# A change to a kernel

A Trainium2 kernel in Tile for eight cores. Each change is traced through the code before it is run; then its result is given, and at the end why.

## The inputs

From the reference program:

~~~python
kernel_name = 'mk_xattn_ffn_d1_seqx_r4_8b2873'
~~~

The reference program's inputs, by name, type and shape, before any split over the cores:

~~~text
x: bfloat16 [32, 128, 256]
ctx_768: bfloat16 [32, 128, 192]
L0_xattn_Wq: bfloat16 [256, 256]
L0_xattn_bq: bfloat16 [256]
L0_xattn_Wk: bfloat16 [192, 256]
L0_xattn_bk: bfloat16 [256]
L0_xattn_Wv: bfloat16 [192, 256]
L0_xattn_bv: bfloat16 [256]
L0_xattn_Wo: bfloat16 [256, 256]
L0_xattn_bo: bfloat16 [256]
L0_ffn_clip_x: bfloat16 [1]
L0_ffn_clip_down: bfloat16 [1]
L0_ffn_w_gate: bfloat16 [704, 256]
L0_ffn_w_up: bfloat16 [704, 256]
L0_ffn_w_down: bfloat16 [256, 704]
~~~

## The kernel

This version passes the check below. Lines that stand in the diff are not repeated here, as marked.

~~~python
import numpy as np
import concourse.tile as tile
from concourse import bass, mybir
F32 = mybir.dt.float32
BF16 = mybir.dt.bfloat16
I8 = mybir.dt.int8
# ... lines 7 to 303 stand in the diff
                eng.dma_start(out=out[4 * r : 4 * r + 4].rearrange("b q c -> q b c"), in_=every[:, r, :, :])
~~~

## The check

Each version is built for the chip and then run in the instruction-level simulator with its race detector on. The run must end, and the outputs must be finite and agree with the reference within bounds. A version can fail by a data race, a semaphore race, a deadlock, NaN or inf, wrong values, a read of memory that it has not written, or a refusal by the build. The simulator fills memory that was never written with NaN and refuses most reads of bytes that still belong to an earlier tile. Tile gives a tile its slot at its first write; tiles of one tag take their slots in the order in which the code first writes them, while other ready work may be reordered; a deadlock over slots is found when the kernel is built.

## Change 1, to the kernel above

~~~diff
--- before.py
+++ after.py
@@ -7,297 +7,504 @@
 AF = mybir.ActivationFunctionType
 OP = mybir.AluOpType
 AX = mybir.AxisListType
+ET = mybir.EngineType
 GROUPS = [list(range(8))]
 B, T, C, CK, H, D, I = 4, 128, 256, 192, 16, 16, 704
 NT = B * T
+IR = I // 8
+HR = C // 8
+ITILES = [(t, 128) for t in range(5)] + [(5, 64)]
 MAGIC = 12582912.0
 EPS = 1e-5
-ITILES = [(t, 128) for t in range(5)] + [(5, 64)]
 def input_shard_spec():
     ax = ("core_a", "core_b", "hbm")
-    return {"x": (ax, None, None), "ctx_768": (ax, None, None)}
+    return {
+        "x": (ax, None, None),
+        "ctx_768": (ax, None, None),
+        "L0_ffn_w_gate": (ax, None),
+        "L0_ffn_w_up": (ax, None),
+        "L0_ffn_w_down": (ax, None),
+    }
 def kernel(tc, ins, outs):
     nc = tc.nc
     out = outs[0]
     from contextlib import ExitStack
-    es = ExitStack()
-    with es:
+    V, A, P, PE = nc.vector, nc.scalar, nc.gpsimd, nc.tensor
+    with ExitStack() as es:
         cst = es.enter_context(tc.sbuf_pool(name="cst", bufs=1))
         sb = es.enter_context(tc.sbuf_pool(name="sb", bufs=1))
         wk = es.enter_context(tc.sbuf_pool(name="wk", bufs=3))
-        xt = cst.tile([128, B, C], BF16, name="xt")
-        ct = cst.tile([128, B, CK], BF16, name="ct")
+        es.enter_context(tc.manual_schedule(engines={ET.PE, ET.Activation, ET.DVE, ET.Pool, ET.SP}))
+        xt = [cst.tile([128, 2, C], BF16, name=f"xt{h}") for h in range(2)]
+        ct = [cst.tile([128, 2, CK], BF16, name=f"ct{h}") for h in range(2)]
         wq = cst.tile([128, 2, C], BF16, name="wq")
-        wk_a = cst.tile([128, C], BF16, name="wk_a")
-        wk_b = cst.tile([64, C], BF16, name="wk_b")
-        wv_a = cst.tile([128, C], BF16, name="wv_a")
-        wv_b = cst.tile([64, C], BF16, name="wv_b")
+        bq = cst.tile([1, C], BF16, name="bq")
+        wk_ = cst.tile([97, 2, C], BF16, name="wk_")
+        wv_ = cst.tile([97, 2, C], BF16, name="wv_")
         wo = cst.tile([128, 2, C], BF16, name="wo")
-        bo_bc = cst.tile([128, C], BF16, name="bo_bc")
-        bcol = cst.tile([128, 3, 2], BF16, name="bcol")
+        bo = cst.tile([1, C], BF16, name="bo")
         clips = cst.tile([1, 2], BF16, name="clips")
-        wg = cst.tile([128, 6, C], BF16, name="wg")
-        wu = cst.tile([128, 6, C], BF16, name="wu")
-        wd = cst.tile([128, 2, I], BF16, name="wd")
-        nc.sync.dma_start(out=xt[:], in_=ins["x"].rearrange("b q c -> q b c"))
-        nc.scalar.dma_start(out=ct[:], in_=ins["ctx_768"].rearrange("b q c -> q b c"))
+        wgu = cst.tile([IR, 2, C], BF16, name="wgu")
+        wd = cst.tile([HR, I], BF16, name="wd")
+        A.dma_start(out=ct[0][:], in_=ins["ctx_768"][0:2].rearrange("b q c -> q b c"))
+        nc.sync.dma_start(out=xt[0][:], in_=ins["x"][0:2].rearrange("b q c -> q b c"))
+        A.dma_start(out=wk_[0:96, :, :], in_=ins["L0_xattn_Wk"].rearrange("(t p) n -> p t n", p=96))
+        nc.sync.dma_start(out=wk_[96:97, 1, :], in_=ins["L0_xattn_bk"][None, :])
         nc.sync.dma_start(out=wq[:], in_=ins["L0_xattn_Wq"].rearrange("(t p) n -> p t n", p=128))
-        nc.scalar.dma_start(out=wk_a[:], in_=ins["L0_xattn_Wk"][0:128, :])
-        nc.sync.dma_start(out=wk_b[:], in_=ins["L0_xattn_Wk"][128:192, :])
-        for j, n in enumerate(("bq", "bk", "bv")):
-            nc.gpsimd.dma_start(out=bcol[:, j, :], in_=ins["L0_xattn_" + n].rearrange("(t p) -> p t", p=128))
-        nc.sync.dma_start(out=wv_a[:], in_=ins["L0_xattn_Wv"][0:128, :])
-        nc.sync.dma_start(out=wv_b[:], in_=ins["L0_xattn_Wv"][128:192, :])
+        nc.sync.dma_start(out=bq[:], in_=ins["L0_xattn_bq"][None, :])
+        nc.sync.dma_start(out=wv_[0:96, :, :], in_=ins["L0_xattn_Wv"].rearrange("(t p) n -> p t n", p=96))
+        nc.sync.dma_start(out=wv_[96:97, 1, :], in_=ins["L0_xattn_bv"][None, :])
+        nc.sync.dma_start(out=ct[1][:], in_=ins["ctx_768"][2:4].rearrange("b q c -> q b c"))
+        nc.sync.dma_start(out=xt[1][:], in_=ins["x"][2:4].rearrange("b q c -> q b c"))
         nc.sync.dma_start(out=wo[:], in_=ins["L0_xattn_Wo"].rearrange("(t p) n -> p t n", p=128))
-        nc.sync.dma_start(out=bo_bc[:], in_=ins["L0_xattn_bo"][:].partition_broadcast(128))
-        nc.sync.dma_start(out=clips[:, 0:1], in_=ins["L0_ffn_clip_x"][None, :])
-        nc.sync.dma_start(out=clips[:, 1:2], in_=ins["L0_ffn_clip_down"][None, :])
-        for w, n in ((wg, "gate"), (wu, "up")):
-            nc.sync.dma_start(out=w[:, 0:5, :], in_=ins["L0_ffn_w_" + n][0:640, :].rearrange("(t p) c -> p t c", p=128))
-            nc.sync.dma_start(out=w[0:64, 5, :], in_=ins["L0_ffn_w_" + n][640:704, :])
-        nc.sync.dma_start(out=wd[:], in_=ins["L0_ffn_w_down"].rearrange("(t p) i -> p t i", p=128))
+        nc.sync.dma_start(out=bo[:], in_=ins["L0_xattn_bo"][None, :])
+        A.preload_act_table_set("natural_log_exp_and_others")
         ident = cst.tile([128, 128], BF16, name="ident")
         identf = cst.tile([128, 128], F32, name="identf")
         mask = cst.tile([128, 2], F32, name="mask")
-        ones_row = cst.tile([1, 128], F32, name="ones_row")
+        warm = cst.tile([128, 512], BF16, name="warm")
         eps_t = cst.tile([128, 1], F32, name="eps_t")
-        mk = np.zeros((128, 2), np.float32)
-        mk[:, 0] = (np.arange(128) % 32) < 16
-        mk[:, 1] = 1 - mk[:, 0]
-        nc.sync.dma_start(out=mask[:], in_=nc.inline_tensor(mk, name="headmask")[:])
-        nc.sync.dma_start(out=identf[:], in_=nc.inline_tensor(np.eye(128, dtype=np.float32), name="eye")[:])
-        nc.vector.tensor_copy(ident[:], identf[:])
-        nc.vector.memset(ones_row[:], 1.0)
-        nc.vector.memset(eps_t[:], EPS)
-        ksc = cst.tile([1, 2], F32, name="ksc")
-        nc.scalar.activation(ksc[:], clips[:], AF.Exp, scale=-1.0)
-        nc.vector.tensor_scalar(ksc[:], ksc[:], 127.0, 127.0, OP.mult, OP.add)
-        nc.vector.reciprocal(ksc[:], ksc[:])
-        qb = cst.tile([128, 2], F32, name="qb")
-        kb = cst.tile([128, 2, 2], F32, name="kb")
-        vb = cst.tile([128, 2], F32, name="vb")
-        nc.vector.tensor_scalar(qb[:], bcol[:, 0, :], 0.25, None, OP.mult)
-        for par in range(2):
-            nc.vector.tensor_scalar(kb[:, :, par], bcol[:, 1, :], mask[:, par : par + 1], None, OP.mult)
-        nc.vector.tensor_copy(vb[:], bcol[:, 2, :])
-        def rstd_of(rs, mv):
-            nc.scalar.activation(rs, mv, AF.Ln, bias=eps_t[:])
-            nc.scalar.activation(rs, rs, AF.Exp, scale=-0.5)
+        ones_b = cst.tile([1, 256], BF16, name="ones_b")
+        cT = sb.tile([97, 2, NT], BF16, name="cT")
+        Va = sb.tile([128, B, H, D + 1], BF16, name="Va")
+        P.memset(ident[:], 0.0)
+        P.affine_select(ident[:], ident[:], [[-1, 128]], OP.not_equal, 1.0, 0, 1)
+        V.memset(warm[:], 0.0)
+        V.memset(cT[96:97, :, :], 1.0)
+        V.memset(eps_t[:], EPS)
+        V.memset(ones_b[:], 1.0)
+        V.tensor_reduce(
+            mask[:], ident[:].rearrange("p (g a e) -> p a g e", g=4, a=2), AX.XY, OP.add
+        )
+        P.memset(Va[:, :, :, D : D + 1], 1.0)
+        P.dma_start(out=wgu[:, 0, :], in_=ins["L0_ffn_w_gate"][:, :])
+        P.dma_start(out=wgu[:, 1, :], in_=ins["L0_ffn_w_up"][:, :])
+        P.dma_start(out=wd[:], in_=ins["L0_ffn_w_down"][:, :])
+        P.dma_start(out=clips[:, 0:1], in_=ins["L0_ffn_clip_x"][None, :])
+        P.dma_start(out=clips[:, 1:2], in_=ins["L0_ffn_clip_down"][None, :])
+        P.tensor_copy(identf[:], ident[:])
         xn = sb.tile([128, B, C], BF16, name="xn")
         xnT = sb.tile([128, 2, NT], BF16, name="xnT")
-        cT_a = sb.tile([128, NT], BF16, name="cT_a")
-        cT_b = sb.tile([64, NT], BF16, name="cT_b")
         QT = sb.tile([128, 2, NT], BF16, name="QT")
         Km = sb.tile([128, 2, 2, NT], BF16, name="Km")
-        Va = sb.tile([128, B, H, D + 1], BF16, name="Va")
-        nc.gpsimd.memset(Va[:, :, :, D : D + 1], 1.0)
         st1 = sb.tile([128, B, 6], F32, name="st1")
         mv1 = sb.tile([128, B, 2], F32, name="mv1")
         rs1 = sb.tile([128, B], F32, name="rs1")
-        for b in range(B):
-            nc.vector.bn_stats(st1[:, b, :], xt[:, b, :])
-            nc.vector.bn_aggr(mv1[:, b, :], st1[:, b, :])
-        rstd_of(rs1[:], mv1[:, :, 1])
-        for b in range(B):
-            nc.vector.tensor_scalar(xn[:, b, :], xt[:, b, :], mv1[:, b, 0:1], rs1[:, b : b + 1], OP.subtract, OP.mult)
-        with tc.psum_pool(name="ps0", bufs=1) as ps0:
-            cps = ps0.tile([128, 2, NT], BF16, name="cps")
-            for b in range(B):
-                nc.tensor.transpose(cps[:, 0, b * T : (b + 1) * T], ct[:, b, 0:128], ident[:])
-                nc.tensor.transpose(cps[0:64, 1, b * T : (b + 1) * T], ct[:, b, 128:192], ident[:])
-            nc.vector.tensor_copy(cT_a[:], cps[:, 0, :])
-            nc.vector.tensor_copy(cT_b[:], cps[0:64, 1, :])
-            xps = ps0.tile([128, 2, NT], BF16, name="xps")
-            for b in range(B):
-                for t in range(2):
-                    nc.tensor.transpose(xps[:, t, b * T : (b + 1) * T], xn[:, b, t * 128 : (t + 1) * 128], ident[:])
-            nc.vector.tensor_copy(xnT[:], xps[:])
-            for t in range(2):
-                kp = ps0.tile([128, NT], F32, name="kp", bufs=2)
-                cs = slice(t * 128, (t + 1) * 128)
-                nc.tensor.matmul(kp[:], lhsT=wk_a[:, cs], rhs=cT_a[:], start=True, stop=False)
-                nc.tensor.matmul(kp[:], lhsT=wk_b[:, cs], rhs=cT_b[:], start=False, stop=True)
-                for par in range(2):
-                    nc.scalar.activation(Km[:, t, par, :], kp[:], AF.Identity, bias=kb[:, t, par : par + 1], scale=mask[:, par : par + 1])
-            for t in range(2):
-                qp = ps0.tile([128, NT], F32, name="qp", bufs=2)
-                cs = slice(t * 128, (t + 1) * 128)
-                for kt in range(2):
-                    nc.tensor.matmul(qp[:], lhsT=wq[:, kt, cs], rhs=xnT[:, kt, :], start=kt == 0, stop=kt == 1)
-                nc.scalar.activation(QT[:, t, :], qp[:], AF.Identity, bias=qb[:, t : t + 1], scale=0.25)
-            for g in range(2):
-                vp = ps0.tile([128, 2, C], F32, name="vp", bufs=2)
-                for bb in range(2):
-                    b = 2 * g + bb
-                    ts = slice(b * T, (b + 1) * T)
-                    nc.tensor.matmul(vp[:, bb, :], lhsT=cT_a[:, ts], rhs=wv_a[:], start=True, stop=False)
-                    nc.tensor.matmul(vp[:, bb, :], lhsT=cT_b[:, ts], rhs=wv_b[:], start=False, stop=True)
-                nc.vector.tensor_copy(
-                    Va[:, 2 * g : 2 * g + 2, :, 0:D], vp[:].rearrange("p b (h d) -> p b h d", d=D)
-                )
-        wgq = sb.tile([128, 6, C], BF16, name="wgq")
-        wuq = sb.tile([128, 6, C], BF16, name="wuq")
-        wdq = sb.tile([128, 2, I], BF16, name="wdq")
-        am_w = sb.tile([128, 14], F32, name="am_w")
-        inv_w = sb.tile([128, 14], F32, name="inv_w")
-        sc_w = sb.tile([128, 14], F32, name="sc_w")
-        nc.vector.memset(am_w[:], 1.0)
-        for w, o in ((wg, 0), (wu, 6)):
-            nc.vector.tensor_reduce(am_w[:, o : o + 5], w[:, 0:5, :], AX.X, OP.max, apply_absolute_value=True)
-            nc.vector.tensor_reduce(am_w[0:64, o + 5 : o + 6], w[0:64, 5, :], AX.X, OP.max, apply_absolute_value=True)
-        nc.vector.tensor_reduce(am_w[:, 12:14], wd[:], AX.X, OP.max, apply_absolute_value=True)
-        nc.vector.tensor_scalar(sc_w[:], am_w[:], 1.0 / 127.0, None, OP.mult)
-        nc.vector.reciprocal(inv_w[:], sc_w[:])
-        for w, q, o, tl in (
-            (wg, wgq, 0, [(t, n, C) for t, n in ITILES]),
-            (wu, wuq, 6, [(t, n, C) for t, n in ITILES]),
-            (wd, wdq, 12, [(0, 128, I), (1, 128, I)]),
-        ):
-            for t, n, f in tl:
-                tmp = wk.tile([128, I], F32, name="wtmp")
-                nc.gpsimd.tensor_scalar(tmp[0:n, 0:f], w[0:n, t, :], inv_w[0:n, o + t : o + t + 1], MAGIC, OP.mult, OP.add)
-                s2 = 1.0 if o < 12 else sc_w[0:n, o + t : o + t + 1]
-                nc.gpsimd.tensor_scalar(q[0:n, t, :], tmp[0:n, 0:f], -MAGIC, s2, OP.add, OP.mult)
-        wgT = sb.tile([128, 2, I], BF16, name="wgT")
-        wuT = sb.tile([128, 2, I], BF16, name="wuT")
-        wdT = sb.tile([128, 6, C], BF16, name="wdT")
-        def transpose_weights(pool):
-            for q, qT in ((wgq, wgT), (wuq, wuT)):
-                for ct2 in range(2):
-                    p = pool.tile([128, I], BF16, name="wps")
-                    for t, n in ITILES:
-                        nc.tensor.transpose(p[:, t * 128 : t * 128 + n], q[0:n, t, ct2 * 128 : (ct2 + 1) * 128], ident[0:n, 0:n])
-                    nc.scalar.copy(qT[:, ct2, :], p[:])
-            for t, n in ITILES:
-                p = pool.tile([128, C], BF16, name="wps")
-                for ht in range(2):
-                    nc.tensor.transpose(p[0:n, ht * 128 : (ht + 1) * 128], wdq[:, ht, t * 128 : t * 128 + n], ident[:])
-                nc.scalar.copy(wdT[0:n, t, :], p[0:n, :])
+        nb1 = sb.tile([128, B], F32, name="nb1")
+        def rstd_of(rs, mv):
+            A.activation(rs, mv, AF.Ln, bias=eps_t[:])
+            A.activation(rs, rs, AF.Exp, scale=-0.5)
         x1 = sb.tile([128, B, C], F32, name="x1")
         xn2 = sb.tile([128, B, C], F32, name="xn2")
-        amx = sb.tile([128, B], F32, name="amx")
+        amx = sb.tile([128, B + 1], F32, name="amx")
+        wdq = sb.tile([HR, I], BF16, name="wdq")
+        msg = sb.tile([128, 4, IR], BF16, name="msg")
+        msgd = sb.tile([128, 6, HR], BF16, name="msgd")
+        ev = sb.tile([128, 4, 8, IR], BF16, name="ev")
+        evd = sb.tile([128, 8, 6, HR], BF16, name="evd")
+        P.memset(msgd[:], 0.0)
+        krow = cst.tile([1, 2, 128], F32, name="krow")
         with tc.psum_pool(name="psA", bufs=1) as psA:
-            for b in range(B):
-                ts = slice(b * T, (b + 1) * T)
-                O = psA.tile([128, H, D + 1], F32, name="O", tag="misc", bufs=2)
-                for r in range(4):
-                    rs_ = slice(32 * r, 32 * r + 32)
-                    S = psA.tile([128, 4, T], F32, name="S", bufs=3)
-                    for t in range(2):
-                        nc.tensor.matmul(S[:, 2 * t : 2 * t + 2, :], lhsT=QT[rs_, t, ts], rhs=Km[rs_, t, :, ts], start=True, stop=True)
-                    m = wk.tile([128, 4], BF16, name="m", bufs=4)
-                    nc.vector.tensor_reduce(m[:], S[:], AX.X, OP.max, negate=True)
-                    ST = psA.tile([128, 4, T], F32, name="ST", bufs=3)
-                    for t in range(2):
-                        for par in range(2):
-                            nc.tensor.matmul(
-                                ST[:, 2 * t + par, :], lhsT=Km[rs_, t, par, ts], rhs=QT[rs_, t, ts],
-                                start=(t + par == 0), stop=False, skip_group_check=True,
-                            )
-                    for j in range(4):
-                        nc.tensor.matmul(
-                            ST[:, j, :], lhsT=m[:, j : j + 1].to_broadcast([128, 128]), rhs=ident[:],
-                            start=False, stop=True, skip_group_check=True,
-                        )
-                    PT = wk.tile([128, 4, T], BF16, name="PT", bufs=4)
-                    nc.scalar.activation(PT[:], ST[:], AF.Exp)
-                    for j in range(4):
-                        h = 8 * (j // 2) + 2 * r + (j % 2)
-                        nc.tensor.matmul(O[:, h, :], lhsT=PT[:, j, :], rhs=Va[:, b, h, :], start=True, stop=True)
+            def ps(shape, dt, name, tag, bufs):
+                return psA.tile(shape, dt, name=name, tag=tag, bufs=bufs)
+            misc = lambda shape, dt, name: ps(shape, dt, name, "misc", 3)
+            def warm_up(n, tag="ST", bufs=2):
+                w = ps([128, 512], F32, "warmp", tag, bufs)
+                for _ in range(n):
+                    PE.matmul(w[:], lhsT=warm[:, 0:128], rhs=warm[:], start=True, stop=True)
+            def ctx_T(h):
+                p = misc([96, 2, 2 * T], BF16, "cps")
+                for bb in range(2):
+                    for kt in range(2):
+                        PE.transpose(p[:, kt, bb * T : (bb + 1) * T], ct[h][:, bb, kt * 96 : (kt + 1) * 96], ident[:])
+                A.copy(cT[0:96, :, h * 256 : (h + 1) * 256], p[:])
+            def k_mm(h):
+                p = misc([128, 2, 2 * T], F32, "kps")
+                hs = slice(h * 256, (h + 1) * 256)
+                for t in range(2):
+                    cs = slice(t * 128, (t + 1) * 128)
+                    PE.matmul(p[:, t, :], lhsT=wk_[0:96, 0, cs], rhs=cT[0:96, 0, hs], start=True, stop=False)
+                    PE.matmul(p[:, t, :], lhsT=wk_[:, 1, cs], rhs=cT[:, 1, hs], start=False, stop=True)
+                return p
+            def k_evac(h, p, t, par, act):
+                o = Km[:, t, par, h * 256 : (h + 1) * 256]
+                if act:
+                    A.activation(o, p[:, t, :], AF.Copy, scale=mask[:, par : par + 1])
+                else:
+                    V.tensor_scalar(o, p[:, t, :], mask[:, par : par + 1], None, OP.mult)
+            def v_mm(h):
+                p = misc([128, 2, C], F32, "vps")
+                for bb in range(2):
+                    ts = slice((2 * h + bb) * T, (2 * h + bb + 1) * T)
+                    PE.matmul(p[:, bb, :], lhsT=cT[0:96, 0, ts], rhs=wv_[0:96, 0, :], start=True, stop=False)
+                    PE.matmul(p[:, bb, :], lhsT=cT[:, 1, ts], rhs=wv_[:, 1, :], start=False, stop=True)
+                A.copy(Va[:, 2 * h : 2 * h + 2, :, 0:D], p[:].rearrange("p b (h d) -> p b h d", d=D))
+            def ln1_stats(h, bb):
+                V.bn_stats(st1[:, 2 * h + bb, :], xt[h][:, bb, :])
+                V.bn_aggr(mv1[:, 2 * h + bb, :], st1[:, 2 * h + bb, :])
+            def ln1_rstd(h):
+                rstd_of(rs1[:, 2 * h : 2 * h + 2], mv1[:, 2 * h : 2 * h + 2, 1])
+            def x_T(h):
+                p = misc([128, 2, 2 * T], BF16, "xps")
+                for bb in range(2):
+                    for kt in range(2):
+                        PE.transpose(p[:, kt, bb * T : (bb + 1) * T], xn[:, 2 * h + bb, kt * 128 : (kt + 1) * 128], ident[:])
+                return p
+            def q_mm(h):
+                p = misc([128, 2, 2 * T], F32, "qps")
+                hs = slice(h * 256, (h + 1) * 256)
+                for t in range(2):
+                    cs = slice(t * 128, (t + 1) * 128)
+                    PE.matmul(p[:, t, :], lhsT=bq[:, cs], rhs=ones_b[:], start=True, stop=False)
+                    for kt in range(2):
+                        PE.matmul(p[:, t, :], lhsT=wq[:, kt, cs], rhs=xnT[:, kt, hs], start=False, stop=kt == 1)
+                return p
+            def q_evac(h, p, t, act):
+                o = QT[:, t, h * 256 : (h + 1) * 256]
+                if act:
+                    A.mul(o, p[:, t, :], 0.25)
+                else:
+                    V.tensor_scalar(o, p[:, t, :], 0.25, None, OP.mult)
+            U = {}
+            def S_mm(u):
+                b, r = divmod(u, 4)
+                ts, rs_ = slice(b * T, (b + 1) * T), slice(32 * r, 32 * r + 32)
+                S = ps([128, 4, T], F32, "S", "S", 3)
+                for t in range(2):
+                    PE.matmul(S[:, 2 * t : 2 * t + 2, :], lhsT=QT[rs_, t, ts], rhs=Km[rs_, t, :, ts], start=True, stop=True)
+                U[u] = {"S": S}
+            def S_max(u):
+                m = wk.tile([128, 4], BF16, name="m", bufs=4)
+                V.tensor_reduce(m[:], U[u]["S"][:], AX.X, OP.max, negate=True)
+                U[u]["m"] = m
+            def ST_mm(u):
+                b, r = divmod(u, 4)
+                ts, rs_ = slice(b * T, (b + 1) * T), slice(32 * r, 32 * r + 32)
+                ST = ps([128, 4, T], F32, "ST", "ST", 2)
+                for j in range(4):
+                    PE.matmul(
+                        ST[:, j, :], lhsT=Km[rs_, j // 2, j % 2, ts], rhs=QT[rs_, j // 2, ts],
+                        start=j == 0, stop=False, skip_group_check=True,
+                    )
+                U[u]["ST"] = ST
+            def m_mm(u):
+                ST, m = U[u]["ST"], U[u]["m"]
+                for j in range(4):
+                    PE.matmul(
+                        ST[:, j, :], lhsT=m[:, j : j + 1].to_broadcast([128, 128]), rhs=ident[:],
+                        start=False, stop=True, skip_group_check=True,
+                    )
+            def exp(u):
+                PT = wk.tile([128, 4, T], BF16, name="PT", bufs=4)
+                A.activation(PT[:], U[u]["ST"][:], AF.Exp)
+                U[u]["PT"] = PT
+            O, X = {}, {}
+            def PV(u):
+                b, r = divmod(u, 4)
+                if r == 0:
+                    O[b] = misc([128, H, D + 1], F32, "O")
+                for j in range(4):
+                    h = 8 * (j // 2) + 2 * r + (j % 2)
+                    PE.matmul(O[b][:, h, :], lhsT=U[u]["PT"][:, j, :], rhs=Va[:, b, h, :], start=True, stop=True)
+            def c1(b):
                 rec = wk.tile([128, H, 1], F32, name="rec")
-                nc.vector.reciprocal(rec[:], O[:, :, D : D + 1])
                 On = wk.tile([128, H, D], BF16, name="On")
-                nc.vector.tensor_tensor(On[:], O[:, :, 0:D], rec[:].to_broadcast([128, H, D]), OP.mult)
-                oT_ps = psA.tile([128, 2, T], BF16, name="oT_ps", tag="misc", bufs=2)
+                V.reciprocal(rec[:], O[b][:, :, D : D + 1])
+                V.tensor_tensor(On[:], O[b][:, :, 0:D], rec[:].to_broadcast([128, H, D]), OP.mult)
+                X.setdefault(b, {})["On"] = On
+            def c2(b):
+                p = misc([128, 2, T], BF16, "oT_ps")
+                oT = wk.tile([128, 2, T], BF16, name="oT")
+                On = X[b]["On"][:].rearrange("p h d -> p (h d)")
                 for t in range(2):
-                    nc.tensor.transpose(oT_ps[:, t, :], On[:].rearrange("p h d -> p (h d)")[:, t * 128 : (t + 1) * 128], ident[:])
-                oT = wk.tile([128, 2, T], BF16, name="oT")
+                    PE.transpose(p[:, t, :], On[:, t * 128 : (t + 1) * 128], ident[:])
+                A.copy(oT[:], p[:])
+                X[b]["oT"] = oT
+            def c3a(b):
+                xp = misc([128, C], F32, "xp")
+                PE.matmul(xp[:], lhsT=ident[:], rhs=xt[b // 2][:, b % 2, :], start=True, stop=False)
+                PE.matmul(xp[:], lhsT=ones_b[:, 0:128], rhs=bo[:], start=False, stop=False)
+                X.setdefault(b, {})["xp"] = xp
+            def c3b(b):
                 for t in range(2):
-                    nc.scalar.activation(oT[:, t, :], oT_ps[:, t, :], AF.Identity, bias=vb[:, t : t + 1])
-                xp = psA.tile([128, C], F32, name="xp", tag="misc", bufs=2)
-                nc.tensor.matmul(xp[:], lhsT=ident[:], rhs=xt[:, b, :], start=True, stop=False)
-                nc.tensor.matmul(xp[:], lhsT=ident[:], rhs=bo_bc[:], start=False, stop=False)
-                for t in range(2):
-                    nc.tensor.matmul(xp[:], lhsT=oT[:, t, :], rhs=wo[:, t, :], start=False, stop=t == 1)
+                    PE.matmul(X[b]["xp"][:], lhsT=X[b]["oT"][:, t, :], rhs=wo[:, t, :], start=False, stop=t == 1)
+            def c4_stats(b):
                 st2 = wk.tile([128, 6], F32, name="st2")
                 mv2 = wk.tile([128, 2], F32, name="mv2")
+                V.bn_stats(st2[:], X[b]["xp"][:])
+                V.bn_aggr(mv2[:], st2[:])
+                X[b]["mv"] = mv2
+            def c4_copy(b):
+                A.copy(x1[:, b, :], X[b]["xp"][:])
+            def c4_rstd(b):
                 rs2 = wk.tile([128, 1], F32, name="rs2")
+                rstd_of(rs2[:], X[b]["mv"][:, 1:2])
+                X[b]["rs"] = rs2
+            def c4_nb(b):
                 nb2 = wk.tile([128, 1], F32, name="nb2")
-                nc.vector.bn_stats(st2[:], xp[:])
-                nc.vector.bn_aggr(mv2[:], st2[:])
-                rstd_of(rs2[:], mv2[:, 1:2])
-                nc.vector.tensor_scalar(nb2[:], mv2[:, 0:1], -1.0, rs2[:], OP.mult, OP.mult)
-                nc.scalar.activation(xn2[:, b, :], xp[:], AF.Identity, bias=nb2[:], scale=rs2[:])
-                nc.scalar.copy(x1[:, b, :], xp[:])
-                nc.vector.tensor_reduce(amx[:, b : b + 1], xn2[:, b, :], AX.X, OP.max, apply_absolute_value=True)
-        def global_scale(pool, am, k, nm):
+                V.tensor_scalar(nb2[:], X[b]["mv"][:, 0:1], -1.0, X[b]["rs"][:], OP.mult, OP.mult)
+                X[b]["nb"] = nb2
+            def c4_xn2(b):
+                P.tensor_scalar(xn2[:, b, :], x1[:, b, :], X[b]["rs"][:], X[b]["nb"][:], OP.mult, OP.add)
+            def c4_max(b):
+                V.tensor_reduce(amx[:, b : b + 1], xn2[:, b, :], AX.X, OP.max, apply_absolute_value=True)
+            W = {}
+            def w_absmax_gu():
+                am = wk.tile([IR, 2], F32, name="am_gu", bufs=1)
+                sc = wk.tile([IR, 2], F32, name="sc_gu", bufs=1)
+                inv = wk.tile([IR, 2], F32, name="inv_gu", bufs=1)
+                V.tensor_reduce(am[:], wgu[:], AX.X, OP.max, apply_absolute_value=True)
+                V.tensor_scalar(sc[:], am[:], 1.0 / 127.0, None, OP.mult)
+                V.reciprocal(inv[:], sc[:])
+                W["gu"] = (sc, inv)
+            def w_absmax_d():
+                sc = wk.tile([HR, 1], F32, name="sc_d", bufs=1)
+                inv = wk.tile([HR, 1], F32, name="inv_d", bufs=1)
+                V.tensor_reduce(sc[:], wd[:], AX.X, OP.max, apply_absolute_value=True)
+                V.tensor_scalar(sc[:], sc[:], 1.0 / 127.0, None, OP.mult)
+                V.reciprocal(inv[:], sc[:])
+                W["d"] = (sc, inv)
+            gq = sb.tile([IR, 2, C], BF16, name="gq")
+            def w_quant():
+                sc, inv = W["gu"]
+                for g in range(2):
+                    tmp = wk.tile([IR, C], F32, name="tmp_gu", bufs=2)
+                    P.tensor_scalar(tmp[:], wgu[:, g, :], inv[:, g : g + 1], MAGIC, OP.mult, OP.add)
+                    P.tensor_scalar(gq[:, g, :], tmp[:], -MAGIC, sc[:, g : g + 1], OP.add, OP.mult)
+                sc, inv = W["d"]
+                tmp = wk.tile([HR, I], F32, name="tmp_d", bufs=1)
+                P.tensor_scalar(tmp[:], wd[:], inv[:], MAGIC, OP.mult, OP.add)
+                P.tensor_scalar(wdq[:], tmp[:], -MAGIC, sc[:], OP.add, OP.mult)
+            def w_T():
+                p = misc([128, 4, IR], BF16, "wps")
+                for g in range(2):
+                    for kt in range(2):
+                        PE.transpose(p[:, 2 * g + kt, :], gq[:, g, kt * 128 : (kt + 1) * 128], ident[0:IR, 0:IR])
+                A.copy(msg[:], p[:])
+                p = misc([128, 6, HR], BF16, "wpd")
+                for t, n in ITILES:
+                    PE.transpose(p[0:n, t, :], wdq[:, t * 128 : t * 128 + n], ident[0:HR, 0:HR])
+                A.copy(msgd[:, 0:5, :], p[:, 0:5, :])
+                A.copy(msgd[0:64, 5, :], p[0:64, 5, :])
+            def w_send():
+                with tc.collective(replica_groups=GROUPS, shared_outs=[ev[:], evd[:]], sems=2) as cc:
+                    r0, r1 = cc.sems
+                    inc = cc.remote_dma_broadcast_einops(ev[:], msg[:], remote_sem=r0, repeat="R p g f -> S p g R f")
+                    incd = cc.remote_dma_broadcast_einops(evd[:], msgd[:], remote_sem=r1, repeat="R p t f -> S p R t f")
+                    cc.wait_inc(r0, inc, acquire=[ev[:]])
+                    cc.wait_inc(r1, incd, acquire=[evd[:]])
+            warm_up(6)
+            ctx_T(0)
+            ln1_stats(0, 0)
+            ln1_stats(0, 1)
+            ln1_rstd(0)
+            kp = k_mm(0)
+            k_evac(0, kp, 0, 0, True)
+            k_evac(0, kp, 0, 1, True)
+            for bb in range(2):
+                V.tensor_scalar(xn[:, bb, :], xt[0][:, bb, :], mv1[:, bb, 0:1], rs1[:, bb : bb + 1], OP.subtract, OP.mult)
+            k_evac(0, kp, 1, 0, False)
+            k_evac(0, kp, 1, 1, False)
+            xp_ = x_T(0)
+            V.tensor_copy(xnT[:, :, 0:256], xp_[:])
+            v_mm(0)
+            qp = q_mm(0)
+            q_evac(0, qp, 0, True)
+            q_evac(0, qp, 1, False)
+            S_mm(0)
+            S_mm(1)
+            ST_mm(0)
+            S_max(0)
+            def early(u):
+                if u == 1:
+                    ln1_stats(1, 0)
+                if u == 2:
+                    ln1_stats(1, 1)
+                b, k = divmod(u - 5, 4)
+                if u >= 5 and b < 3:
+                    if k == 0:
+                        c1(b)
+                    if k == 2:
+                        c4_stats(b)
+                        c4_copy(b)
+                    if k == 3:
+                        c4_nb(b)
+                        c4_xn2(b)
+                b, k = divmod(u - 10, 4)
+                if u >= 10 and k == 0 and b < 2:
+                    c4_max(b)
+            def late(u):
+                if u == 0:
+                    ctx_T(1)
+                if u == 1:
+                    W["kp"] = k_mm(1)
+                    k_evac(1, W["kp"], 0, 0, True)
+                if u == 2:
+                    ln1_rstd(1)
+                    k_evac(1, W["kp"], 0, 1, True)
+                    V.tensor_scalar(
+                        nb1[:, 2:4], mv1[:, 2:4, 0], -1.0, None, OP.mult
+                    )
+                    V.tensor_tensor(nb1[:, 2:4], nb1[:, 2:4], rs1[:, 2:4], OP.mult)
+                    for b in (2, 3):
+                        P.tensor_scalar(xn[:, b, :], xt[1][:, b - 2, :], rs1[:, b : b + 1], nb1[:, b : b + 1], OP.mult, OP.add)
+                if u == 3:
+                    k_evac(1, W["kp"], 1, 0, True)
+                    k_evac(1, W["kp"], 1, 1, True)
+                    v_mm(1)
+                if u == 4:
+                    p = x_T(1)
+                    A.copy(xnT[:, :, 256:512], p[:])
+                if u == 5:
+                    p = q_mm(1)
+                    q_evac(1, p, 0, True)
+                    q_evac(1, p, 1, True)
+                if u == 6:
+                    w_absmax_gu()
+                if u == 7:
+                    w_absmax_d()
+                    w_quant()
+                if u == 13:
+                    w_T()
+                    w_send()
+                b, k = divmod(u - 5, 4)
+                if u >= 5 and b < 3:
+                    if k == 0:
+                        c2(b)
+                        c3a(b)
+                    if k == 1:
+                        c3b(b)
+                    if k == 2:
+                        c4_rstd(b)
+            for u in range(16):
+                early(u)
+                if u + 1 < 16:
+                    S_max(u + 1)
+                m_mm(u)
+                exp(u)
+                if u + 2 < 16:
+                    S_mm(u + 2)
+                if u + 1 < 16:
+                    ST_mm(u + 1)
+                if u >= 1:
+                    PV(u - 1)
+                late(u)
+            kinv = cst.tile([1, 2], F32, name="kinv")
+            A.activation(kinv[:], clips[:], AF.Exp, scale=-1.0)
+            V.tensor_scalar(kinv[:], kinv[:], 127.0, 127.0, OP.mult, OP.add)
+            V.reciprocal(kinv[:], kinv[:])
+            V.tensor_copy(krow[:], kinv[:].unsqueeze(2).to_broadcast([1, 2, 128]))
+            b = 3
+            c4_nb(2)
+            c4_xn2(2)
+            c3a(b)
+            PV(15)
+            c1(b)
+            c4_max(2)
+            c2(b)
+            c3b(b)
+            c4_stats(b)
+            mm = wk.tile([128, 2], F32, name="mm", bufs=1)
+            c4_rstd(b)
+            V.tensor_reduce(mm[:, 0:1], X[b]["xp"][:], AX.X, OP.max)
+            V.tensor_reduce(mm[:, 1:2], X[b]["xp"][:], AX.X, OP.min)
+            c4_nb(b)
+            V.tensor_scalar(amx[:, 3:5], mm[:], X[b]["rs"][:], X[b]["nb"][:], OP.mult, OP.add)
+            A.activation(xn2[:, b, :], X[b]["xp"][:], AF.Identity, bias=X[b]["nb"][:], scale=X[b]["rs"][:])
+            c4_copy(b)
+        def max_send(pool, am, nm):
             mine = cst.tile([1, 1], F32, name="mine" + nm)
             every = cst.tile([1, 8], F32, name="every" + nm)
             a1 = cst.tile([128, 1], F32, name="a1" + nm)
-            nc.vector.tensor_reduce(a1[:], am, AX.X, OP.max)
+            V.tensor_reduce(a1[:], am, AX.X, OP.max, apply_absolute_value=True)
             p1 = pool.tile([1, 128], F32, name="p1")
-            nc.tensor.transpose(p1[:], a1[:], identf[:])
-            nc.vector.tensor_reduce(mine[:], p1[:], AX.X, OP.max)
-            nc.vector.tensor_scalar(mine[:], mine[:], k, None, OP.mult)
+            PE.transpose(p1[:], a1[:], identf[:])
+            V.tensor_reduce(mine[:], p1[:], AX.X, OP.max)
             with tc.collective(replica_groups=GROUPS, shared_outs=[every[:]], sems=1) as cc:
                 (recv,) = cc.sems
                 inc = cc.remote_dma_broadcast_einops(every[:], mine[:], remote_sem=recv, repeat="R p f -> S p (R f)")
                 cc.wait_inc(recv, inc, acquire=[every[:]])
+            return every
+        def max_scale(pool, every, k, nm):
             p2 = pool.tile([128, 8], F32, name="p2")
-            nc.tensor.matmul(p2[:], lhsT=ones_row[:], rhs=every[:], start=True, stop=True)
+            PE.matmul(p2[:], lhsT=k, rhs=every[:], start=True, stop=True)
             s = cst.tile([128, 1], F32, name="s" + nm)
             inv = cst.tile([128, 1], F32, name="inv" + nm)
-            nc.vector.tensor_reduce(s[:], p2[:], AX.X, OP.max)
-            nc.vector.reciprocal(inv[:], s[:])
+            V.tensor_reduce(s[:], p2[:], AX.X, OP.max)
+            V.reciprocal(inv[:], s[:])
             return s, inv
         xq = sb.tile([128, 2, NT], BF16, name="xq")
         xq8 = sb.tile([128, 2, NT], I8, name="xq8")
+        xTs = sb.tile([128, 2, NT], F32, name="xTs")
+        hT = sb.tile([128, 6, NT], BF16, name="hT")
+        amh = sb.tile([128, 2, 6], F32, name="amh")
         with tc.psum_pool(name="psB", bufs=1) as psB:
-            transpose_weights(psB)
+            everyx = max_send(psB, amx[:], "x")
+            A.preload_act_table(AF.Silu)
             xT = psB.tile([128, 2, NT], F32, name="xT")
-            for t in range(2):
-                for b in range(B):
-                    nc.tensor.transpose(xT[:, t, b * T : (b + 1) * T], xn2[:, b, t * 128 : (t + 1) * 128], identf[:])
-            sx, invx = global_scale(psB, amx[:], ksc[:, 0:1], "x")
-            nc.scalar.activation(xq8[:, 0, :], xT[:, 0, :], AF.Copy, scale=invx[:])
-            nc.vector.tensor_scalar(xq8[:, 1, :], xT[:, 1, :], invx[:], None, OP.mult)
-            nc.scalar.copy(xq[:, 0, :], xq8[:, 0, :])
-            nc.vector.tensor_copy(xq[:, 1, :], xq8[:, 1, :])
-        asc = sb.tile([128, 12], F32, name="asc")
-        nc.vector.tensor_scalar(asc[:], sc_w[:, 0:12], sx[:], None, OP.mult)
-        hT = sb.tile([128, 6, NT], F32, name="hT")
-        amh = sb.tile([128, 6], F32, name="amh")
-        nc.vector.memset(amh[:], 0.0)
+            for half in range(2):
+                hs = slice(half * 256, (half + 1) * 256)
+                for b in (2 * half, 2 * half + 1):
+                    for t in range(2):
+                        PE.transpose(xT[:, t, b * T : (b + 1) * T], xn2[:, b, t * 128 : (t + 1) * 128], identf[:])
+                if half == 0:
+                    V.tensor_copy(xTs[:, :, hs], xT[:, :, hs])
+                else:
+                    A.copy(xTs[:, :, hs], xT[:, :, hs])
+            warmB = psB.tile([128, 512], F32, name="warmB")
+            for _ in range(8):
+                PE.matmul(warmB[:], lhsT=warm[:, 0:128], rhs=warm[:], start=True, stop=True)
+            sx, invx = max_scale(psB, everyx, krow[:, 0, :], "x")
+            V.tensor_scalar(xq8[:, :, 0:256], xTs[:, :, 0:256], invx[:], None, OP.mult)
+            V.tensor_copy(xq[:, :, 0:256], xq8[:, :, 0:256])
+            A.activation(xq8[:, :, 256:512], xTs[:, :, 256:512], AF.Copy, scale=invx[:])
+            A.copy(xq[:, :, 256:512], xq8[:, :, 256:512])
+        V.memset(amh[:], 0.0)
+        V.memset(hT[64:128, 5, :], 0.0)
+        hmin = wk.tile([128, NT], BF16, name="hmin", bufs=1)
         with tc.psum_pool(name="psC", bufs=3) as psC:
             for t, n in ITILES:
                 G = psC.tile([128, NT], F32, name="G")
-                U = psC.tile([128, NT], F32, name="U")
+                Up = psC.tile([128, NT], F32, name="Up")
                 isl = slice(t * 128, t * 128 + n)
-                for wT, P in ((wgT, G), (wuT, U)):
-                    for kt in range(2):
-                        nc.tensor.matmul(P[0:n, :], lhsT=wT[:, kt, isl], rhs=xq[:, kt, :], start=kt == 0, stop=kt == 1)
+                for g, Pt in ((0, G), (1, Up)):
+                    for hs in (slice(0, 256), slice(256, 512)) if t == 0 else (slice(0, 512),):
+                        for kt in range(2):
+                            PE.matmul(
+                                Pt[0:n, hs], lhsT=ev[:, 2 * g + kt, :, :].rearrange("p r f -> p (r f)")[:, isl],
+                                rhs=xq[:, kt, hs], start=kt == 0, stop=kt == 1,
+                            )
                 sg = wk.tile([128, NT], F32, name="sg")
-                nc.scalar.activation(sg[0:n, :], G[0:n, :], AF.Silu, scale=asc[0:n, t : t + 1])
-                nc.vector.scalar_tensor_tensor(hT[0:n, t, :], U[0:n, :], asc[0:n, 6 + t : 7 + t], sg[0:n, :], OP.mult, OP.mult)
-                nc.vector.tensor_reduce(amh[0:n, t : t + 1], hT[0:n, t, :], AX.X, OP.max, apply_absolute_value=True)
+                A.activation(sg[0:n, :], G[0:n, :], AF.Silu, scale=sx[0:n, :])
+                V.tensor_tensor_reduce(
+                    hT[0:n, t, :], Up[0:n, :], sg[0:n, :], sx[0:n, :], -3.0e38, OP.mult, OP.max, accum_out=amh[0:n, 0, t : t + 1]
+                )
+                V.tensor_scalar(hmin[0:n, :], hT[0:n, t, :], 1.0, None, OP.mult, OP.min, accum_out=amh[0:n, 1, t : t + 1])
         ot = sb.tile([128, B, C], BF16, name="ot")
         every = sb.tile([128, 8, B, C], BF16, name="every")
         hq8 = sb.tile([128, 6, NT], I8, name="hq8")
         hq = sb.tile([128, 6, NT], BF16, name="hq")
         with tc.psum_pool(name="psD", bufs=1) as psD:
-            sh, invh = global_scale(psD, amh[:], ksc[:, 1:2], "h")
+            everyh = max_send(psD, amh[:].rearrange("p a t -> p (a t)"), "h")
+            warmD = psD.tile([128, 512], F32, name="warmD")
+            for _ in range(10):
+                PE.matmul(warmD[:], lhsT=warm[:, 0:128], rhs=warm[:], start=True, stop=True)
+            sh, invh = max_scale(psD, everyh, krow[:, 1, :], "h")
+            yps = []
             for b in range(B):
                 ts = slice(b * T, (b + 1) * T)
-                for n, tsl in ((128, slice(0, 5)), (64, slice(5, 6))):
-                    nc.vector.tensor_scalar(hq8[0:n, tsl, ts], hT[0:n, tsl, ts], invh[0:n, :], None, OP.mult)
-                    nc.scalar.copy(hq[0:n, tsl, ts], hq8[0:n, tsl, ts])
-                yp = psD.tile([128, C], F32, name="yp", bufs=2)
+                V.tensor_scalar(hq8[:, :, ts], hT[:, :, ts], invh[:], None, OP.mult)
+                A.copy(hq[:, :, ts], hq8[:, :, ts])
+                yp = psD.tile([128, C], F32, name="yp", bufs=3)
                 for t, n in ITILES:
-                    nc.tensor.matmul(yp[:], lhsT=hq[0:n, t, ts], rhs=wdT[0:n, t, :], start=t == 0, stop=t == 5)
-                nc.vector.scalar_tensor_tensor(ot[:, b, :], yp[:], sh[:], x1[:, b, :], OP.mult, OP.add)
+                    PE.matmul(yp[:], lhsT=hq[0:n, t, ts], rhs=evd[0:n, :, t, :], start=t == 0, stop=t == 5)
+                yps.append(yp)
+                if b >= 1:
+                    V.scalar_tensor_tensor(ot[:, b - 1, :], yps[b - 1][:], sh[:], x1[:, b - 1, :], OP.mult, OP.add)
+            V.scalar_tensor_tensor(ot[:, 3, :], yps[3][:], sh[:], x1[:, 3, :], OP.mult, OP.add)
             with tc.collective(replica_groups=GROUPS, shared_outs=[every[:]], sems=1) as cc:
                 (recv,) = cc.sems
-                inc = cc.remote_dma_broadcast_einops(every[:], ot[:], remote_sem=recv, repeat="R p b c -> S p R b c".replace("S p R b c", "S p R b c"))
+                inc = cc.remote_dma_broadcast_einops(every[:], ot[:], remote_sem=recv, repeat="R p b c -> S p R b c")
                 cc.wait_inc(recv, inc, acquire=[every[:]])
             for r in range(8):
                 eng = nc.sync if r % 2 == 0 else nc.scalar
~~~

### Trace

1. The diff, in order.
 - Constants: `IR = 88`, `HR = 32`; the input spec also shards the FFN gate, up and down weights.
 - `tc.manual_schedule` over five engines.
 - Loads: `xt`/`ct` in halves, `wk_`/`wv_` as [97,2,C] with the bias in row 96, row tiles `bq`, `bo`, slices `wgu`, `wd`.
 - `ident` comes from `affine_select`, `mask` from a reduction of it, `cT[96:97]` is ones.
 - `psA`: tags `misc` (3), `S` (3), `ST` (2).
 - Attention becomes a hand-ordered pipeline of 16 units with `early` and `late` work.
 - Each core quantizes its weight slice, transposes it and broadcasts it into `ev`/`evd` with two semaphores.
 - `global_scale` is split into `max_send` and `max_scale`; `krow` carries the clip factor.
 - FFN: scales folded into weights, `hT` in bf16, max and min through `accum_out`; `psD` has three `yp` slots.

2. PSUM space. `kps` is 2*256*4 = 2048 bytes, one bank; `S` and `ST` are 4*128*4 = 2048. `psA` is 3+3+2 = 8 banks. `psB`: `p1` 1, `xT` 2, `warmB` 1, `p2` 1, so 5. `psC`: 2 names times 3 = 6. `psD`: `p1`, `warmD`, `p2`, three `yp` = 6. All fit in eight.

3. Can `misc` starve under the fixed order? Before the loop: cps, kps, xps, vps, qps, each drained by an evacuation written before a fourth tile is needed. u=0 takes cps1, drained at once. u=1: `PV(0)` takes O0, then kps1; kps1 is last read at u=3 by `k_evac(1, ..., 1, 1, True)`. u=3: vps1 is the third, drained by `A.copy`. u=4: xps1 is requested with only O0 still live. u=5: `c1(0)` in `early` reads O0 last, `PV(4)` takes O1, then qps1, oT_ps and xp0 follow. At xp0 only O1 and perhaps the drained qps1/oT_ps hold slots. xp0 is last read at u=7 by `c4_copy`. u=13: O3, wps, wpd, oT_ps, xp2, with the middle three drained at once. Tail: O3 and xp3 live, oT_ps third. Slots come from a free pool, and every needed one is freed by an earlier line. No cycle appears.

4. Other rotating tags. `S(0)`, `S(1)` exist before the loop; at u=0 `S_mm(2)` takes the third. At u=1 `S_mm(3)` needs S(0), read by `S_max(0)` before the loop. `ST_mm(u+1)` follows `exp(u)`; its slot was used by ST(u-1), already read. `yp` for b=3 needs yp0, read at b=1 by the `yps[b - 1]` line. Closed.

5. Are pipeline inputs written before use? `S_mm(8)` runs at u=6; `QT` for batches 2 and 3 is written at u=5 and `Km` by u=3. `PV(8)` at u=9 needs `v_mm(1)` from u=3. `c1(0)` at u=5 follows `PV(3)` at u=4. `c4_nb(0)` at u=8 follows `c4_rstd(0)` at u=7. For b=2, `c4_stats`/`c4_copy` are at u=15 early, `c4_rstd(2)` late, and the tail supplies `c4_nb(2)` and `c4_xn2(2)`. `X[b]` for b=3 is made by `c3a`, and `c1` uses `setdefault`, so `xp` survives.

6. Is row 96 read unwritten? `wk_[96:97, 0, :]` has no writer, but the t=0 operand is `wk_[0:96, 0, cs]`. The 97-row operand uses index 1, which has the bias, against `cT[:, 1, hs]`, whose row 96 is ones. `(t p)` with p=96 matches the context transposes at `kt * 96`. The masked evacuation gives mask*(K+bk), as before.

7. `mask[p,a]` sums ident over g and e: column j = 32g+16a+e, so it is 1 when (p//16)%2 = a. This equals the removed `mk`.

8. Accumulation bits. The Trainium skill's PSUM page says that a `first_mm` clears the bits of the whole bank and quadrants, not the data. `k_mm`, `q_mm` and `v_mm` finish group t=0 before t=1 starts. In `ST_mm` only j=0 starts; j=1..3 find clear bits and overwrite, then `m_mm` adds. `xp` stays open from `c3a` to `c3b`, but the matmuls in between go to other tiles, hence other banks. The split halves of `G` at t=0 are also closed in turn.

9. Engines. Do the Pool ops touch PSUM? `c4_xn2` reads `x1` in SBUF; quantization uses `wgu`, `gq`, `wd`; `xn` uses `xt[1]`. None reads PSUM. Pool's DMA loads were already bf16 in the passing version's HWDGE loads, so no cast arises. The bf16 Vector outputs of this kernel go into SBUF.

10. Weight exchange. `gq` is [88,2,256]; four transposes fill `wps`, each 176 bytes, 4-byte aligned. `ev` flattened over (r f) is 704, index r*88+f, which matches the shard rows. For down, `msgd[64:128, 5, :]` has no transpose, but `P.memset(msgd[:], 0.0)` writes it. `evd[0:n, :, t, :]` gives 8*32 = 256 columns in rank order. Both waits name their own semaphore and acquire their own buffer, and `ev`/`evd` have no earlier user.

11. Scales. `amx[:, 0:3]` is filled by `c4_max(0)`, (1) at u=10, 14 and (2) in the tail; columns 3:5 hold max*rs+nb and min*rs+nb. `max_send` takes absolute values, so the maximum is right. `kinv` = 1/(127(1+exp(-clip))), broadcast into `krow`, multiplies the eight maxima in the matmul. `sc` is folded into `gq`, and only `sx` remains at the activation.

12. Does bf16 cost too much? `gq` and `hT` take relative rounding of up to 2^-8. On an int8 grid that can move a value near 127 by up to about half a step, no more than the quantization itself, and the old `wdq` was already rounded so.

13. FFN padding. `amh` is zeroed; rows 64:128 of column 5 stay 0. `hT[64:128, 5, :]` is zeroed, so the full `hq8` op reads only written bytes. Whether `tensor_tensor_reduce` accepts the pointer `sx[0:n, :]` as its scale, and `tensor_scalar` a `min` accumulator, the Trainium skill does not say for these calls; pointer scalars and accumulator outputs as such it does describe.

14. Weighing. No certain fault was met. The riskiest new accesses are the remote writes into `ev` and `evd`, closed by `cc.wait_inc(r0, inc, acquire=[ev[:]])` and its `r1` twin; next is slot pressure on `misc`, closed by `c1(b)` in `early` before the next O. The residual doubt lies in the two accumulator calls and the bf16 rounding. The forecast is a pass.

Verdict before the run: it passes the check (chance of passing: 77 in 100).

### Result

The version passed the check.

## Why change 1 passed

A near version read memory that it had not written, or went out of bounds:

~~~text
concourse.bass_interp.WorkerFailure: Worker process crashed during simulation: 1 (exit code 1), 2 (exit code 1), 3 (exit code 1), 4 (exit code 1), 5 (exit code 1), 6 (exit code 1), 7 (exit code 1), 8 (exit code 1)
Worker 1 raised RuntimeError: Attempt to read data for sbuf tensor amx_165 (id: 37) accessed memory that's partially uninitialized
(The other workers' errors are in this exception's `raised`, and on stderr.)
~~~

From that version to this one (the hunks that bear on the fault; 2 others are left out):

~~~diff
--- before.py
+++ after.py
@@ -322,14 +322,15 @@
                     ln1_stats(1, 1)
                 b, k = divmod(u - 5, 4)
-                if u >= 5 and k == 0 and b < 3:
-                    c1(b)
-                b, k = divmod(u - 8, 4)
-                if u >= 8 and b < 3 and k == 0:
-                    c4_stats(b)
-                    c4_copy(b)
-                if u >= 8 and b < 3 and k == 1:
-                    c4_nb(b)
-                    c4_xn2(b)
-                if u >= 8 and b < 3 and k == 3:
+                if u >= 5 and b < 3:
+                    if k == 0:
+                        c1(b)
+                    if k == 2:
+                        c4_stats(b)
+                        c4_copy(b)
+                    if k == 3:
+                        c4_nb(b)
+                        c4_xn2(b)
+                b, k = divmod(u - 10, 4)
+                if u >= 10 and k == 0 and b < 2:
                     c4_max(b)
             def late(u):
@@ -367,10 +368,10 @@
                     w_T()
                     w_send()
-                b, k = divmod(u - 6, 4)
-                if u >= 6 and b < 3:
+                b, k = divmod(u - 5, 4)
+                if u >= 5 and b < 3:
                     if k == 0:
                         c2(b)
+                        c3a(b)
                     if k == 1:
-                        c3a(b)
                         c3b(b)
                     if k == 2:
@@ -395,10 +396,10 @@
             V.tensor_copy(krow[:], kinv[:].unsqueeze(2).to_broadcast([1, 2, 128]))
             b = 3
-            X[3] = {}
+            c4_nb(2)
+            c4_xn2(2)
             c3a(b)
             PV(15)
-            xp3 = X[3]["xp"]
             c1(b)
-            X[3]["xp"] = xp3
+            c4_max(2)
             c2(b)
             c3b(b)
~~~

The change breaks most easily at the end of the hand-written loop, where batch 2's last pieces must still be issued after u = 15. Here `c4_stats(2)` and `c4_copy(2)` run at u = 15 in `early`, and `c4_rstd(2)` at u = 15 in `late`. The tail then adds `c4_nb(2)`, `c4_xn2(2)` and `c4_max(2)`. With `c4_max(0)` at u = 10, `c4_max(1)` at u = 14 and `amx[:, 3:5]` in the tail, all five columns exist before `max_send` reduces them.

The near version used `divmod(u - 8, 4)` in `early`. Batch 2's `c4_stats` would have fallen at u = 16, past `range(16)`, and its `c4_rstd`, under `divmod(u - 6, 4)`, at u = 16 too. Its tail called nothing for batch 2, so column 2 of `amx` had no writer. That column's writer, `c4_max(2)`, would have fallen at u = 19. The only line that reads `amx` is the reduction of `amx[:]` in `max_send`, and the message names `amx_165` as partially uninitialized.

The deciding rule comes from the message and the check: a Vector reduction, such as the one of `amx[:]` here, may not read memory never written. The exchange holds because later reads of `ev` and `evd` wait for the announced counts.

The trace in hindsight. Steps 5 and 11 decided it: they place batch 2's remaining calls in the tail and account for all five `amx` columns, which is exactly what the near version lacked. The recount agrees: 8, 5, 6 and 6 banks; `c4_max` at u = 10 and 14; 176-byte transposes; 704 and 256 exchanged columns.

Step 13 left open whether `tensor_tensor_reduce` takes `sx[0:n, :]` and whether `tensor_scalar` takes a `min` accumulator; the pass settles that for the build and simulator, as it does step 12's rounding for these inputs. Step 3's slot argument is borne out by the build. Step 14 ranked the remote writes riskiest, while the near version broke at the `amx` coverage. Chip behaviour: not run.

To carry over. When a loop is software-pipelined by hand with offsets such as `divmod(u - 5, 4)`, compute the trip of each stage for the last batches and check that every stage past the final trip is issued in the tail before a whole-buffer read.
